# A change to a kernel

A Trainium2 kernel in raw Bass. Each change is traced through the code before it is run; then its result is given, and at the end why.

## The inputs

From the reference program:

~~~python
kernel_name = 'mk_adj_preln_d4_adj_64_060e91'
~~~

The reference program's inputs, by name, type and shape:

~~~text
x: float32 [4096, 64]
adj: float32 [4096, 4096]
L0_gnn_W: float32 [64, 64]
L0_gnn_b: float32 [64]
L0_gnn_scale: float32 []
L0_gnn_Wq: float32 [64, 64]
L0_gnn_bq: float32 [64]
L0_gnn_scale_q: float32 []
L0_gnn_Wk: float32 [64, 64]
L0_gnn_bk: float32 [64]
L0_gnn_scale_k: float32 []
L0_gnn_att_bias: float32 []
L0_gnn_att_scale: float32 []
L1_gnn_weight: float32 [64, 64]
L1_gnn_bias: float32 [64]
L2_gnn_t: float32 [1]
L3_gnn_W: float32 [64, 128]
~~~

## The kernel

This version passes the check below. Parts that the changes do not touch are left out, as marked.

~~~python
from contextlib import ExitStack
import concourse.bass as bass
from concourse import mybir
F32 = mybir.dt.float32
F16 = mybir.dt.float16
BF16 = mybir.dt.bfloat16
F8 = mybir.dt.float8e4
I32 = mybir.dt.int32
I16 = mybir.dt.int16
ALU = mybir.AluOpType
ACT = mybir.ActivationFunctionType
AX = mybir.AxisListType
P = 128
LO = 2.0 ** 11
CUT = 100
BIAS = 127
EPS = 1e-5
TINY = 1e-8
FLT_MAX = 3.4028235e38
RSQRT_SEED = float(0x5F3759DF)
NC_ = P + 2 * 64 + 2
def gnn_program(nc, x_in, adj_in, w0_in, wqk_in, scalars_in, w1_in, w3h_in, w3n_in, consts_in, rank_in, out):
    N, D = x_in.shape
    T = N // P
    CH = 512
    CT = CH // P
    C = N // CH
    HALF = T // 2
    assert D == 64 and T == 32 and C == 8
    ctx = ExitStack()
    with ctx:
        def sb(name, shape, dt):
            return ctx.enter_context(nc.sbuf_tensor(name, shape, dt))
        def sem(name):
            return ctx.enter_context(nc.semaphore(name))
        adj8 = sb("adj8", [P, C, T, CH], F8)
        x = sb("x", [P, T, D], F32)
        feat = sb("feat", [P, T, D], F32)
        keys = sb("keys", [P, 2, N], F16)
        queries = sb("queries", [P, N], F16)
# ... lines 41 to 55 left out
        ident16 = sb("ident16", [P, P], F16)
        rank_w = sb("rank_w", [P, P], BF16)
        carry_w = sb("carry_w", [P, P], BF16)
        st = sb("st", [P, 6, HALF], F32)
        stlq = sb("stlq", [P, 6 * 2 * 16], F32)
        stp = sb("stp", [P, 6, CT], F32)
# ... lines 62 to 65 left out
        GT = HALF
        QT = 8
        turned = scratch[:, 0:4096].rearrange("p (r n) -> p r n", r=2)
        pair_rows = [scratch[:, at:at + 5 * D // 2 * QT].bitcast(F16).rearrange("p (t w) -> p t w", t=QT)
                     for at in (4096, 0)]
        rank_f32 = scratch[:, 4096:4352]
        stl = scratch[:, 5376:5568].rearrange("p (k t) -> p k t", k=6)
        stq = stlq[:, :].rearrange("p (k r t) -> p k r t", k=6, r=2)
        pairs_a = scratch[:, 0:2048].bitcast(F16).rearrange("p (t w) -> p t w", t=T)
        sums = scratch[:, 2048:4096].rearrange("p (r n) -> p r n", r=4)
        ysb = scratch[:, 4096:5120].rearrange("p (r t d) -> p r t d", r=4, t=CT)
        tmp_p = scratch[:, 5120:5632].rearrange("p (r t d) -> p r t d", r=2, t=CT)
        pairs_b = queries[:, :].rearrange("p (t w) -> p t w", t=T)
        rdeg = keys[:, :, :].rearrange("p a n -> p (a n)").bitcast(F32)
        att_bytes = att[:, :, :].rearrange("p r n -> p (r n)")
        NW = 8
        weights = att_bytes[:, 0:NW * CH // 2].bitcast(BF16).rearrange("p (r n) -> p r n", r=NW)
        weight_bits = att_bytes[:, 0:NW * CH // 2].bitcast(I16).rearrange("p (r n) -> p r n", r=NW)
        squares = att_bytes.rearrange("p (r n) -> p r n", r=3)
        qk_rows = squares[:, 2, :].rearrange("p (t w) -> p t w", t=QT)
        tmp_v = att_bytes[:, 2048:2560].rearrange("p (r t d) -> p r t d", r=2, t=CT)
        h_turned = att_bytes[:, 0:2 * CH].rearrange("p (r n) -> p r n", r=2)
        ps = ctx.enter_context(nc.psum_tensor("ps", [P, 8, CH], F32))
        ps_flat = ps[:, :, :].rearrange("p b n -> p (b n)")
        ps16 = ps_flat.bitcast(F16).rearrange("p (b n) -> p b n", b=8)
        x_loaded = [sem(f"x_loaded{g}") for g in range(2)]
        small_loaded = sem("small_loaded")
        scal_loaded = sem("scal_loaded")
        consts_loaded = sem("consts_loaded")
        warmed = sem("warmed")
        adj_loaded = [[sem(f"adj_loaded{c}_{h}") for h in range(2)] for c in range(C)]
        consts_cast = sem("consts_cast")
        ones_set = sem("ones_set")
# ... lines 99 to 108 left out
        qk_factor_pool = sem("qk_factor_pool")
        qk_rows_ready = sem("qk_rows_ready")
        high_ready = sem("high_ready")
        ln_centred = sem("ln_centred")
        h_ready = sem("h_ready")
# ... lines 114 to 123 left out
        pairs_turned = sem("pairs_turned")
        pairs_stored = sem("pairs_stored")
        z_ready = sem("z_ready")
        sig_ready = sem("sig_ready")
        att_ready = sem("att_ready")
        att_used = sem("att_used")
        y_copied = [sem(f"y_copied{l}") for l in range(4)]
# ... lines 131 to 136 left out
        sum_ready = {l: sem(f"sum_ready{l}") for l in (2, 3)}
        sum_copied = [sem(f"sum_copied{l}") for l in range(4)]
        count_ready = sem("count_ready")
        deg_read = sem("deg_read")
        deg_ready = sem("deg_ready")
        y_ready = [sem(f"y_ready{l}") for l in range(4)]
        h3_turned_ps = sem("h3_turned_ps")
        h3_turned_sb = sem("h3_turned_sb")
        out_ready = sem("out_ready")
        out_stored = sem("out_stored")
        def chunk_tiles(c):
            return slice(c * CT, (c + 1) * CT)
        L0_CHUNKS = list(range(C))[::-1]
        STEPS = T // 2
        L0 = [(c, (k + STEPS // 2) % STEPS) for c in L0_CHUNKS for k in range(STEPS)]
        ROUND = C // 2
        L1 = [(r, b, r * ROUND + q) for r in range(2) for b in range(T)[::-1] for q in range(ROUND)]
        OPEN = 6
        QK_POOL = [1, 3]
        BY_DVE = {0: [], 1: [4, 5, 6], 2: [0, 1, 3, 4, 6, 7]}
        BY_POOL = {0: L0_CHUNKS, 1: [0, 1, 2, 3, 7], 2: [2, 5]}
        def wait_updated(eng, layer, chunks):
            for by, done in ((BY_DVE[layer], node_dve[layer]), (BY_POOL[layer], node_pool[layer])):
                last = max([by.index(c) + 1 for c in chunks if c in by], default=0)
                if last:
                    eng.wait_ge(done, last)
        def chain(eng, counter):
            n = [0]
            def do(ins):
                n[0] += 1
                ins.then_inc(counter, 1)
                eng.wait_ge(counter, n[0])
            return do
        def rsqrt(eng, do, y, v, t, vh):
            do(eng.tensor_scalar(y.bitcast(I32), v.bitcast(I32), -0.5, RSQRT_SEED, ALU.mult, ALU.add))
            do(eng.tensor_scalar(vh, v, -0.5, 1.0, ALU.mult, ALU.mult))
            for _ in range(3):
                do(eng.tensor_tensor(t, y, y, ALU.mult))
                do(eng.tensor_tensor(t, t, vh, ALU.mult))
                if eng is gpsimd:
                    do(eng.tensor_scalar(t, t, 1.0, 1.5, ALU.mult, ALU.add))
                    do(eng.tensor_tensor(y, y, t, ALU.mult))
                else:
                    do(eng.scalar_tensor_tensor(y, t, 1.5, y, ALU.add, ALU.mult))
        def lorentz_factor(eng, do, S, scale_times, done):
            scale_times(eng, do, S)
            do(eng.tensor_tensor(S[2], S[0], S[0], ALU.mult))
            do(eng.tensor_scalar(S[2], S[2], 1.0, -1.0, ALU.mult, ALU.add))
            do(eng.tensor_scalar(S[1], S[1], FLT_MAX, TINY, ALU.min, ALU.max))
            do(eng.tensor_tensor(S[1], S[1], S[2], ALU.mult))
            rsqrt(eng, do, S[3], S[1], S[4], S[5])
            eng.tensor_tensor(S[3], S[3], S[2], ALU.mult).then_inc(done, 1)
        def feature_times(eng, do, S):
            do(eng.tensor_scalar(S[0], S[0], exps[:, 0:1], 1.1, ALU.mult, ALU.add))
        def qk_times(eng, do, S):
            times = S[0].rearrange("p (t s) -> p t s", s=2)
            do(eng.tensor_tensor(times, times, exps[:, 1:3].unsqueeze(1).to_broadcast([P, QT, 2]), ALU.mult))
            do(eng.tensor_scalar(S[0], S[0], 1.0, 1.1, ALU.mult, ALU.add))
        def qk_stats(u):
            return [stq[:, k, u % 2, :] for k in range(6)]
        def row_sum(eng, do, total, v, work):
            if eng is not gpsimd:
                do(eng.tensor_reduce(total, v, AX.X, ALU.add))
                return
            width = D // 2
            do(eng.tensor_tensor(work[:, :, 0:width], v[:, :, 0:width], v[:, :, width:D], ALU.add))
            while width > 2:
                width //= 2
                do(eng.tensor_tensor(work[:, :, 0:width], work[:, :, 0:width], work[:, :, width:2 * width], ALU.add))
            do(eng.tensor_tensor(total, work[:, :, 0], work[:, :, 1], ALU.add))
        def spread(v, n):
            return v.unsqueeze(2).to_broadcast([P, v.shape[1], n])
        def node_update(eng, do, layer, c, y, s, tmp, pairs, done):
            on_dve = eng is not gpsimd
            tiles = chunk_tiles(c)
            X, H = x[:, tiles, :], feat[:, tiles, :]
# ... lines 213 to 248 left out
            if on_dve:
                do(eng.scalar_tensor_tensor(h, a, 0.0, spread(s[:, 2], D), ALU.max, ALU.mult))
            else:
                do(eng.tensor_scalar(a, a, FLT_MAX, 0.0, ALU.min, ALU.max))
                do(eng.tensor_tensor(h, a, spread(s[:, 2], D), ALU.mult))
            hi, lo = pairs[:, tiles, 0:D], pairs[:, tiles, D:2 * D]
            do(eng.tensor_scalar(hi, h, 1.0, 1.0, ALU.mult, ALU.mult))
            do(eng.tensor_tensor(a, h, hi, ALU.subtract))
            if layer == 0:
                do(eng.tensor_tensor(X, X, scal[:, 5:5 + D].unsqueeze(1).to_broadcast([P, CT, D]), ALU.add))
            eng.tensor_scalar(lo, a, LO, 1.0, ALU.mult, ALU.mult).then_inc(done, 1)
            eng.wait_ge(done, (BY_DVE if on_dve else BY_POOL)[layer].index(c) + 1)
        gpsimd = nc.gpsimd
        block = ctx.enter_context(nc.Block())
        @block.sync
        def _(sp):
            xr = x_in.rearrange("(t p) d -> p t d", p=P)
            for g in (1, 0):
                sp.dma_start(x[:, g * GT:(g + 1) * GT, :], xr[:, g * GT:(g + 1) * GT, :]).then_inc(x_loaded[g], 16)
            for dst, src in ((w0, w0_in), (wqk, wqk_in), (rank_f32, rank_in), (c1, w1_in),
                             (w3h, w3h_in), (c3, w3n_in)):
                sp.dma_start(dst[:, :], src).then_inc(small_loaded, 16)
            outr = out.rearrange("(t p) d -> p t d", p=P)
            for c in range(C):
                sp.wait_ge(out_ready, c + 1)
                sp.dma_start(outr[:, chunk_tiles(c), :], x[:, chunk_tiles(c), :]).then_inc(out_stored, 16)
            sp.wait_ge(out_stored, 16 * C)
        @block.gpsimd
        def _(pool):
            for c in L0_CHUNKS:
                for h in (1, 0):
                    dst = adj8[:, c, h * HALF:(h + 1) * HALF, :].rearrange("p b n -> p (b n)")
                    src = adj_in[:, c, h * HALF * CH:(h + 1) * HALF * CH]
                    pool.dma_start(dst, src, max_dma_last_dim=2048).then_inc(adj_loaded[c][h], 16)
            assert pool is gpsimd
            do = chain(pool, pool_step)
            pool.wait_ge(exps_ready, 1)
            for u in QK_POOL:
                pool.wait_ge(qk_summed, u + 1)
                lorentz_factor(pool, do, qk_stats(u), qk_times, qk_factor_pool)
            pool.wait_ge(pairs_stored, 3 * T // QT)
            for layer, pairs in ((0, pairs_a), (1, pairs_b), (2, pairs_a)):
                for c in BY_POOL[layer]:
                    n = L0_CHUNKS.index(c) if layer == 0 else c
                    pool.wait_ge(y_copied[layer], n + 1)
                    node_update(pool, do, layer, c, ysb[:, n % 4], stp, tmp_p, pairs, node_pool[layer])
        @block.scalar
        def _(act):
            act.dma_start(scal_row[:, :], scalars_in).then_inc(scal_loaded, 16)
            act.dma_start(consts[:, :], consts_in).then_inc(consts_loaded, 16)
            act.wait_ge(scal_spread, 1)
            act.activation(scal[:, :], ps[:, 7, 0:5 + D], ACT.Copy).then_inc(scal_copied, 1)
            act.wait_ge(scal_copied, 1)
            act.activation(exps[:, :], scal[:, 0:3], ACT.Exp).then_inc(exps_ready, 1)
            act.wait_ge(exps_ready, 1)
            act.activation(warm[:, :], scal[:, 0:1], ACT.Sigmoid).then_inc(warmed, 1)
            for g in range(2):
                act.wait_ge(ln_centred, g + 1)
                for q in range(2):
                    tiles = slice((1 - g) * GT + q * QT, (1 - g) * GT + (q + 1) * QT)
                    act.activation(squares[:, g, q * QT * D:(q + 1) * QT * D].rearrange("p (t d) -> p t d", d=D),
                                   feat[:, tiles, :], ACT.Square).then_inc(ln_squares, 1)
            def turned_to_sb(u, ps_sem, sb_sem):
                act.wait_ge(ps_sem, u + 1)
                act.activation(turned[0:D, u // 2, (u % 2) * QT * P:(u % 2 + 1) * QT * P],
                               ps_flat[0:D, (u % 2) * QT * P:(u % 2 + 1) * QT * P], ACT.Copy).then_inc(sb_sem, 1)
            def lorentz_inputs(view, sq, times, ready, n, acted):
                act.wait_ge(ready, n + 1)
                act.activation(times, view[..., 0], ACT.Sigmoid).then_inc(acted, 1)
                act.activation(sq, view, ACT.Square).then_inc(acted, 1)
            def feat_inputs(g):
                lin = ps_flat[:, (4 + 2 * g) * CH:(6 + 2 * g) * CH].rearrange("p (t d) -> p t d", d=D)
                lorentz_inputs(lin, squares[:, (2 + g) % 3, :].rearrange("p (t d) -> p t d", d=D),
                               stl[:, 0, g * GT:(g + 1) * GT], lin_ready, 2 * g + 1, lin_acted)
            def qk_inputs(u):
                if u >= 2:
                    act.wait_ge(qk_rows_ready, u - 1)
                lin = ps_flat[:, (4 + 2 * (u % 2)) * CH:(6 + 2 * (u % 2)) * CH]
                lorentz_inputs(lin.rearrange("p (t s d) -> p t s d", s=2, d=D),
                               squares[:, (u + 1) % 2, :].rearrange("p (t s d) -> p t s d", s=2, d=D),
                               stq[:, 0, u % 2, :].rearrange("p (t s) -> p t s", s=2),
                               qk_ready, u, qk_acted)
            def high_halves(u):
                act.wait_ge(qk_rows_ready, u + 1)
                if u >= 2:
                    act.wait_ge(pairs_turned, 3 * (u - 1))
                rows = pair_rows[u % 2]
                act.activation(rows[:, :, D:2 * D], qk_rows[:, :, D:2 * D], ACT.Copy).then_inc(high_ready, 1)
                act.activation(rows[:, :, 3 * D:4 * D], qk_rows[:, :, 0:D], ACT.Copy).then_inc(high_ready, 1)
            def store_pairs(u):
                tiles = (1 - u // 2) * GT + u % 2 * QT
                cols = slice(tiles * P, (tiles + QT) * P)
                for m, dst in enumerate((keys[:, 0, cols], keys[:, 1, cols], queries[:, cols])):
                    act.wait_ge(pairs_turned, 3 * u + m + 1)
                    act.activation(dst, ps16[:, m, :], ACT.Copy).then_inc(pairs_stored, 1)
            for u in range(2):
                turned_to_sb(u, h_turned_ps, h_turned_sb)
            feat_inputs(0)
            for u in range(2, 4):
                turned_to_sb(u, h_turned_ps, h_turned_sb)
            feat_inputs(1)
            for u in range(2):
                turned_to_sb(u, f_turned_ps, f_turned_sb)
            qk_inputs(0)
            for u in range(2, 4):
                turned_to_sb(u, f_turned_ps, f_turned_sb)
            qk_inputs(1)
            high_halves(0)
            qk_inputs(2)
            high_halves(1)
            store_pairs(0)
            qk_inputs(3)
            store_pairs(1)
            for u in (2, 3):
                high_halves(u)
                store_pairs(u)
            act.wait_ge(z_params, 1)
            for n in range(len(L0) + 5):
                if n < len(L0):
                    act.wait_ge(z_ready, n + 1)
                    z = ps[:, 2 * (n % 3):2 * (n % 3) + 2, :]
                    act.activation(z, z, ACT.Sigmoid, scale=zscale[:, :], bias=zbias[:, :]).then_inc(sig_ready, 1)
                if n >= STEPS and n % STEPS == 2 or n == len(L0) + 2:
                    i = (n - 3) // STEPS
                    act.wait_ge(att_used, (i + 1) * STEPS)
                    act.activation(sums[:, i % 4, :], ps[:, 6 + i % 2, :], ACT.Copy).then_inc(sum_copied[0], 1)
                if n >= STEPS and n % STEPS == 4 or n == len(L0) + 4:
                    i = (n - 5) // STEPS
                    act.wait_ge(y_ready[0], i + 1)
                    if i >= 4:
                        wait_updated(act, 0, [L0_CHUNKS[i - 4]])
                    act.activation(ysb[:, i % 4], ps[:, 6 + i % 2, 0:CT * D].rearrange("p (t d) -> p t d", d=D),
                                   ACT.Copy).then_inc(y_copied[0], 1)
            for r in range(2):
                for n in range(r * len(L1) // 2, (r + 1) * len(L1) // 2):
                    if n % 2 == 0:
                        act.wait_ge(rank_ready, n + 1)
                        if n >= NW:
                            act.wait_ge(weight_used, n - NW + 1)
                        act.activation(weight_bits[:, n % NW, :], ps[:, L1[n][2] % ROUND, :], ACT.Relu)\
                           .then_inc(weight_act, 1)
                for q in range(ROUND):
                    c = r * ROUND + q
                    act.wait_ge(weight_used, (r + 1) * len(L1) // 2 - ROUND + q + 1)
                    act.activation(sums[:, q, :], ps[:, 4 + q, :], ACT.Copy).then_inc(sum_copied[1], 1)
                for q in range(ROUND):
                    c = r * ROUND + q
                    act.wait_ge(y_ready[1], c + 1)
                    if c < 4:
                        wait_updated(act, 0, L0_CHUNKS[4:])
                    else:
                        wait_updated(act, 1, [c - 4])
                    act.activation(ysb[:, c % 4], ps[:, q, 0:CT * D].rearrange("p (t d) -> p t d", d=D), ACT.Copy).then_inc(y_copied[1], 1)
            for c in range(C):
                act.wait_ge(sum_ready[2], c + 1)
                act.activation(sums[:, c % 4, :], ps[:, c % OPEN, :], ACT.Copy).then_inc(sum_copied[2], 1)
                act.wait_ge(y_ready[2], c + 1)
                if c < 4:
# ... lines 407 to 409 left out
                act.activation(ysb[:, c % 4], ps[:, 6 + c % 2, 0:CT * D].rearrange("p (t d) -> p t d", d=D),
                               ACT.Copy).then_inc(y_copied[2], 1)
            for c in range(C):
                act.wait_ge(h3_turned_ps, c + 1)
                if c >= 2:
                    act.wait_ge(y_ready[3], c - 1)
                act.activation(h_turned[0:D, c % 2, :], ps[0:D, 6, :], ACT.Copy).then_inc(h3_turned_sb, 1)
        @block.tensor
        def _(pe):
            pe.wait_ge(scal_loaded, 16)
            pe.wait_ge(ones_set, 1)
            pe.matmul(ps[:, 7, 0:5 + D], ones_row[:, :], scal_row[:, :], start=True, stop=True).then_inc(scal_spread, 1)
            pe.wait_ge(scal_copied, 1)
            def turn(u, ready, ps_sem, free_sem, n):
                pe.wait_ge(ready, u // 2 + 1)
                if n:
                    pe.wait_ge(free_sem, n)
                for t in range(QT):
                    at = u % 2 * QT + t
                    last = pe.transpose(ps_flat[0:D, at * P:(at + 1) * P], feat[:, (1 - u // 2) * GT + at, :], ident)
                last.then_inc(ps_sem, 1)
            def linear(u):
                pe.wait_ge(h_turned_sb, u + 1)
                for t in range(QT):
                    at = u % 2 * QT + t
                    last = pe.matmul(ps[:, 4 + u, t * D:(t + 1) * D], turned[0:D + 1, u // 2, at * P:(at + 1) * P],
                                     w0[:, :], start=t == 0, stop=True, skip_group_check=True)
                last.then_inc(lin_ready, 1)
            def linear_qk(u):
                pe.wait_ge(f_turned_sb, u + 1)
                if u < 2:
                    pe.wait_ge(feat_ready, u + 1)
                else:
                    pe.wait_ge(qk_rows_ready, u - 1)
                for t in range(QT):
                    b = 4 + 2 * (u % 2) + t // 4
                    last = pe.matmul(ps[:, b, (t % 4) * P:(t % 4 + 1) * P],
                                     turned[0:D + 1, u // 2, (u % 2 * QT + t) * P:(u % 2 * QT + t + 1) * P],
                                     wqk[:, :], start=t % 4 == 0, stop=True, skip_group_check=True)
                last.then_inc(qk_ready, 1)
            def turn_pairs(u):
                pe.wait_ge(qk_pairs, u + 1)
                if u == 0:
                    pe.wait_ge(f_turned_sb, 4)
                for m, at in enumerate((D, 0, 3 * D)):
                    if u:
                        pe.wait_ge(pairs_stored, 3 * (u - 1) + m + 1)
                    for t in range(QT):
                        last = pe.transpose(ps16[:, m, t * P:(t + 1) * P], pair_rows[u % 2][:, t, at:at + P], ident16[:, :])
                    last.then_inc(pairs_turned, 1)
            pe.wait_ge(consts_loaded, 16)
            turn(0, h_ready, h_turned_ps, None, 0)
            turn(1, h_ready, h_turned_ps, None, 0)
            pe.wait_ge(small_loaded, 16 * 6)
            pe.wait_ge(ones_set, 3)
            linear(0)
            linear(1)
            turn(2, h_ready, h_turned_ps, h_turned_sb, 1)
# ... lines 468 to 470 left out
            turn(0, feat_ready, f_turned_ps, h_turned_sb, 3)
            turn(1, feat_ready, f_turned_ps, h_turned_sb, 4)
            linear_qk(0)
            turn(2, feat_ready, f_turned_ps, f_turned_sb, 1)
            turn(3, feat_ready, f_turned_ps, f_turned_sb, 2)
            linear_qk(1)
            linear_qk(2)
            turn_pairs(0)
            linear_qk(3)
            for u in (1, 2, 3):
                turn_pairs(u)
            def combine(layer, c, slot, bank):
                pe.wait_ge(sum_copied[layer], c + 1)
                for t in range(CT):
                    y = ps[:, bank, t * D:(t + 1) * D]
                    w = {0: both, 1: c1[:, :], 2: c2, 3: c3[:, :]}[layer]
                    last = pe.matmul(y, sums[:, slot, t * P:(t + 1) * P], w, start=t == 0, stop=layer != 3,
                                     skip_group_check=True)
                    if layer == 3:
                        last = pe.matmul(y, h_turned[0:D, c % 2, t * P:(t + 1) * P], w3h[:, :], start=False,
                                         stop=True, skip_group_check=True)
                last.then_inc(y_ready[layer], 1)
            LAG = 2
            for n in range(len(L0) + LAG + 4):
                if n < len(L0):
                    c, k = L0[n]
                    if n == 0:
                        pe.wait_ge(pairs_stored, 3 * T // QT)
                    if n >= 3:
                        pe.wait_ge(att_ready, n - 2)
                    for h in range(2):
                        z = ps[:, 2 * (n % 3) + h, :]
                        j = slice((2 * k + h) * P, (2 * k + h + 1) * P)
                        q = queries[:, c * CH:(c + 1) * CH]
                        pe.matmul(z, keys[:, 0, j], q, start=True, stop=False)
                        last = pe.matmul(z, keys[:, 1, j], q, start=False, stop=True)
                    last.then_inc(z_ready, 1)
                if LAG <= n < len(L0) + LAG:
                    m = n - LAG
                    c, k = L0[m]
                    i, first = m // STEPS, m % STEPS == 0
                    if first and i >= 2:
                        pe.wait_ge(y_copied[0], i - 1)
                    pe.wait_ge(att_ready, m + 1)
                    for h in range(2):
                        last = pe.matmul(ps[h * D:(h + 1) * D, 6 + i % 2, :], feat[:, 2 * k + h, :],
                                         att[:, m % 3, h * CH:(h + 1) * CH], start=first,
                                         stop=m % STEPS == STEPS - 1)
                    last.then_inc(att_used, 1)
                if n >= STEPS + LAG + 3 and (n - LAG - 3) % STEPS == 0 or n == len(L0) + LAG + 3:
                    combine(0, (n - LAG - 3) // STEPS - 1, ((n - LAG - 3) // STEPS - 1) % 4,
                            6 + ((n - LAG - 3) // STEPS - 1) % 2)
            pe.wait_ge(consts_cast, 5)
            HALF1 = len(L1) // 2
            for r in range(2):
                for s in range(HALF1 + LAG):
                    if s < HALF1:
# ... lines 528 to 530 left out
                        if r == 0 and s == 0:
                            pe.wait_ge(att_ready, len(L0))
                        if r == 1 and s < ROUND:
                            pe.wait_ge(y_copied[1], s + 1)
                        pe.matmul(ps[:, q, :], rank_w[:, :], adj8[:, c, b, :], start=b == T - 1, stop=True,
                                  skip_group_check=True).then_inc(rank_ready, 1)
                    if s >= LAG:
# ... lines 538 to 540 left out
                        if n % 2 == 0:
                            pe.wait_ge(weight_act, n // 2 + 1)
                        else:
                            pe.wait_ge(weight_dve, n // 2 + 1)
                        last = pe.matmul(ps[:, q, :], carry_w[:, :], adj8[:, c, b, :], start=False, stop=True,
                                         skip_group_check=True)
                        if b == 0:
                            last.then_inc(count_ready, 1)
                        if r == 0 and b % CT == CT - 1:
                            wait_updated(pe, 0, [b // CT])
                        if r == 0 and b == T - 1:
                            pe.wait_ge(y_copied[0], C)
                        if r == 1 and b == T - 1:
                            pe.wait_ge(sum_copied[1], ROUND)
                        last = pe.matmul(ps[:, 4 + q, :], pairs_a[:, b, :], weights[:, n % NW, :], start=b == T - 1,
                                         stop=b == 0)
                        last.then_inc(weight_used, 1)
                for q in range(ROUND):
                    if q == 0:
                        pe.wait_ge(deg_read, r * ROUND + ROUND)
                    combine(1, r * ROUND + q, q, q)
            def aggregate(layer, pairs, c, blocks, first, final):
                for b in blocks:
                    last = pe.matmul(ps[:, c % OPEN, :], pairs[:, b, :], adj8[:, c, b, :],
                                     start=first and b == blocks[0], stop=final and b == blocks[-1])
                if final:
                    last.then_inc(sum_ready[layer], 1)
            def chunk_blocks(a, b):
                return list(range(a * CT, b * CT))
            for layer, pairs in ((2, pairs_b), (3, pairs_a)):
                segments = [(0, 4), (4, 5), (5, 6), (6, 7), (7, 8)] if layer == 2 else \
                    [(0, 2), (2, 3), (3, 4), (4, 5), (5, 6), (6, 7), (7, 8)]
                for a, b in segments[:-1]:
                    wait_updated(pe, layer - 1, range(a, b))
                    for c in range(OPEN):
                        if a == 0 and layer == 2:
                            pe.wait_ge(y_copied[1], C)
                        if a == 0 and layer == 3:
                            pe.wait_ge(sum_copied[2], c + 1 + (OPEN if c < C - OPEN else 0))
                        aggregate(layer, pairs, c, chunk_blocks(a, b), a == 0, False)
                a, b = segments[-1]
                wait_updated(pe, layer - 1, range(a, b))
                for c in range(C + 1):
                    if c < OPEN:
                        aggregate(layer, pairs, c, chunk_blocks(a, b), False, True)
                    elif c < C:
                        pe.wait_ge(sum_copied[layer], c - OPEN + 1)
                        aggregate(layer, pairs, c, chunk_blocks(0, b), True, True)
                    if layer == 3 and c < C:
# ... lines 590 to 593 left out
                        for t in range(CT):
                            last = pe.transpose(ps[0:D, 6, t * P:(t + 1) * P], feat[:, c * CT + t, :], ident)
                        last.then_inc(h3_turned_ps, 1)
                    if c >= 1:
                        m = c - 1
# ... lines 599 to 606 left out
        def _(dve):
# ... lines 608 to 611 left out
            def rows_of(g):
                tiles = slice((1 - g) * GT, (2 - g) * GT)
                return x[:, tiles, :], feat[:, tiles, :]
            def x_sum(g):
                dve.wait_ge(x_loaded[1 - g], 16)
                do(dve.tensor_reduce(stl[:, g, 0:GT], rows_of(g)[0], AX.X, ALU.add))
            def centre(g):
                X, H = rows_of(g)
                dve.scalar_tensor_tensor(H, spread(stl[:, g, 0:GT], D), -1.0 / D, X, ALU.mult, ALU.add)\
                   .then_inc(ln_centred, 1)
            def variance(g):
                dve.wait_ge(ln_squares, 2 * g + 2)
                sq = squares[:, g, :].rearrange("p (t d) -> p t d", d=D)
                do(dve.tensor_reduce(st[:, 2, :], sq, AX.X, ALU.add))
                do(dve.tensor_scalar(st[:, 2, :], st[:, 2, :], 1.0 / D, EPS, ALU.mult, ALU.add))
            def normalise(g):
                rsqrt(dve, do, st[:, 3, :], st[:, 2, :], st[:, 4, :], st[:, 5, :])
                H = rows_of(g)[1]
                dve.wait_ge(ln_centred, g + 1)
                dve.scalar_tensor_tensor(H, H, 0.0, spread(st[:, 3, :], D), ALU.max, ALU.mult)\
                   .then_inc(h_ready, 1)
# ... lines 633 to 646 left out
            dve.wait_ge(consts_loaded, 16)
            dve.tensor_copy(ident16[:, :], ident).then_inc(consts_cast, 1)
            dve.tensor_copy(rank_w[:, :], rank_f32[:, 0:P]).then_inc(consts_cast, 1)
            dve.tensor_copy(carry_w[:, :], rank_f32[:, P:2 * P]).then_inc(consts_cast, 1)
            dve.tensor_scalar(c1[:, :], c1[:, :], hilo1, None, ALU.mult).then_inc(consts_cast, 1)
            dve.tensor_scalar(c3[:, :], c3[:, :], hilo3, None, ALU.mult).then_inc(consts_cast, 1)
            def feature_stats(g):
                return [stl[:, k, g * GT:(g + 1) * GT] for k in range(6)]
            def sum_squares(g):
                sq = squares[:, (2 + g) % 3, :].rearrange("p (t d) -> p t d", d=D)
                dve.wait_ge(lin_acted, 2 * g + 2)
                do(dve.tensor_reduce(feature_stats(g)[1], sq[:, :, 1:D], AX.X, ALU.add))
                lorentz_factor(dve, do, feature_stats(g), feature_times, lin_factor)
                dve.wait_ge(lin_factor, g + 1)
            def features(g):
                lin = ps_flat[:, (4 + 2 * g) * CH:(6 + 2 * g) * CH].rearrange("p (t d) -> p t d", d=D)
                F = feat[:, (1 - g) * GT:(2 - g) * GT, :]
                dve.wait_ge(h_turned_ps, 2 * g + 2)
                do(dve.tensor_tensor(F, lin, spread(stl[:, 3, g * GT:(g + 1) * GT], D), ALU.mult))
                dve.tensor_copy(F[:, :, 0], stl[:, 0, g * GT:(g + 1) * GT]).then_inc(feat_ready, 1)
            def qk_sum_squares(u):
                sq = squares[:, (u + 1) % 2, :].rearrange("p (t s d) -> p t s d", s=2, d=D)
                dve.wait_ge(qk_acted, 2 * u + 2)
                dve.tensor_reduce(stq[:, 1, u % 2, :].rearrange("p (t s) -> p t s", s=2), sq[:, :, :, 1:D],
                                  AX.X, ALU.add).then_inc(qk_summed, 1)
            def queries_keys(u):
                lin = ps_flat[:, (4 + 2 * (u % 2)) * CH:(6 + 2 * (u % 2)) * CH]\
                    .rearrange("p (t s d) -> p t s d", s=2, d=D)
                times, factors = (stq[:, k, u % 2, :].rearrange("p (t s) -> p t s", s=2) for k in (0, 3))
                rows = qk_rows.rearrange("p t (s d) -> p t s d", s=2)
                if u in QK_POOL:
                    dve.wait_ge(qk_factor_pool, QK_POOL.index(u) + 1)
                else:
                    lorentz_factor(dve, do, qk_stats(u), qk_times, qk_factor_dve)
                    dve.wait_ge(qk_factor_dve, u // 2 + 1)
                do(dve.tensor_tensor(rows, lin, factors.unsqueeze(3).to_broadcast([P, QT, 2, D]), ALU.mult))
                do(dve.tensor_scalar(rows[:, :, 0, 0], times[:, :, 0], -1.0, None, ALU.mult))
                dve.tensor_copy(rows[:, :, 1, 0], times[:, :, 1]).then_inc(qk_rows_ready, 1)
            def low_halves(u):
                klo, khi, klo2, qhi, qlo = (pair_rows[u % 2][:, :, m * D:(m + 1) * D] for m in range(5))
                dve.wait_ge(high_ready, 2 * u + 2)
                do(dve.tensor_tensor(klo, qk_rows[:, :, D:2 * D], khi, ALU.subtract))
                do(dve.tensor_tensor(qlo, qk_rows[:, :, 0:D], qhi, ALU.subtract))
                dve.tensor_copy(klo2, klo).then_inc(qk_pairs, 1)
            for g in range(2):
                sum_squares(g)
                features(g)
            qk_sum_squares(0)
            queries_keys(0)
            qk_sum_squares(1)
            low_halves(0)
            qk_sum_squares(2)
            queries_keys(1)
            low_halves(1)
            queries_keys(2)
            qk_sum_squares(3)
            low_halves(2)
            queries_keys(3)
            low_halves(3)
            for n, (c, k) in enumerate(L0):
                dve.wait_ge(sig_ready, n + 1)
                if n < 2 * STEPS or k % (STEPS // 2) == 0:
                    dve.wait_ge(adj_loaded[c][1 if 2 * k >= HALF else 0], 16)
                if n >= 3:
                    dve.wait_ge(att_used, n - 2)
                dve.tensor_tensor(att[:, n % 3, :].rearrange("p (h i) -> p h i", h=2),
                                  ps[:, 2 * (n % 3):2 * (n % 3) + 2, :],
                                  adj8[:, c, 2 * k:2 * k + 2, :], ALU.mult).then_inc(att_ready, 1)
            for r in range(2):
                for n in range(r * len(L1) // 2, (r + 1) * len(L1) // 2):
                    if n % 2 == 1:
                        dve.wait_ge(rank_ready, n + 1)
                        if n >= NW:
                            dve.wait_ge(weight_used, n - NW + 1)
                        dve.tensor_scalar(weight_bits[:, n % NW, :], ps[:, L1[n][2] % ROUND, :], 0.0, None, ALU.max)\
                           .then_inc(weight_dve, 1)
                        if r == 1:
                            w = ROUND * CH // (len(L1) // 4)
                            at = (n - len(L1) // 2) // 2 * w
                            dve.wait_ge(deg_read, ROUND)
                            dve.reciprocal(rdeg[:, at:at + w], rdeg[:, at:at + w]).then_inc(deg_ready, 1)
                for q in range(ROUND):
                    c = r * ROUND + q
                    dve.wait_ge(count_ready, c + 1)
                    dve.tensor_scalar(rdeg[:, c * CH:(c + 1) * CH], ps[:, q, :], -1.0 / P, 1.0, ALU.mult, ALU.max)\
                       .then_inc(deg_read, 1)
            for layer, pairs in ((1, pairs_b), (2, pairs_a)):
# ... lines 734 to 736 left out
            SLICES = len(L1) // 4
            for c in range(C + 1):
                if c < C:
                    dve.wait_ge(deg_ready, SLICES + max(0, c - ROUND + 1))
                    dve.wait_ge(sum_ready[3], c + 1)
                    if c == 0:
# ... lines 743 to 745 left out
                    dve.tensor_tensor(sums[:, c % 4, :], ps[:, c % OPEN, :], rdeg[:, c * CH:(c + 1) * CH], ALU.mult)\
                       .then_inc(sum_copied[3], 1)
                    if c < ROUND:
                        at = (c + ROUND) * CH
                        dve.reciprocal(rdeg[:, at:at + CH], rdeg[:, at:at + CH]).then_inc(deg_ready, 1)
                if c >= 1:
                    m = c - 1
                    dve.wait_ge(y_ready[3], m + 1)
                    X = x[:, chunk_tiles(m), :]
                    dve.scalar_tensor_tensor(X, ps[:, 7, 0:CT * D].rearrange("p (t d) -> p t d", d=D), 0.0, X,
                                             ALU.max, ALU.add).then_inc(out_ready, 1)
def kernel(**inputs):
    import numpy as np
# ... lines 759 to 761 left out
    N, D = a["x"].shape
    T, C = N // 128, 8
# ... lines 764 to 790 left out
    args = [nc.dram_tensor(k, v.shape, mybir.dt.from_np(v.dtype), kind="ExternalInput").ap()
            for k, v in arrays.items()]
    out = nc.dram_tensor("out", (N, D), F32, kind="ExternalOutput").ap()
# ... lines 794 to 797 left out
~~~

## The check

Each version is built for the chip and then run in the instruction-level simulator with its race detector on. The run must end, and the outputs must be finite and agree with the reference within bounds. A version can fail by a data race, a semaphore race, a deadlock, NaN or inf, wrong values, a read of memory that it has not written, or a refusal by the build. The simulator fills memory that was never written with NaN and refuses most reads of bytes that still belong to an earlier tile.

## Change 1, to the kernel above

~~~diff
--- before.py
+++ after.py
@@ -81,8 +81,11 @@
         NW = 8
         weights = att_bytes[:, 0:NW * CH // 2].bitcast(BF16).rearrange("p (r n) -> p r n", r=NW)
         weight_bits = att_bytes[:, 0:NW * CH // 2].bitcast(I16).rearrange("p (r n) -> p r n", r=NW)
-        squares = att_bytes.rearrange("p (r n) -> p r n", r=3)
-        qk_rows = squares[:, 2, :].rearrange("p (t w) -> p t w", t=QT)
+        LATE = 2
+        late = adj8[:, 0:LATE, :, :].rearrange("p c b n -> p (c b n)").bitcast(F32)\
+            .rearrange("p (r n) -> p r n", n=QT * P)
+        squares = late[:, 0:3, :]
+        qk_rows = [late[:, 3 + r, :].rearrange("p (t w) -> p t w", t=QT) for r in range(2)]
         tmp_v = att_bytes[:, 2048:2560].rearrange("p (r t d) -> p r t d", r=2, t=CT)
         h_turned = att_bytes[:, 0:2 * CH].rearrange("p (r n) -> p r n", r=2)
         ps = ctx.enter_context(nc.psum_tensor("ps", [P, 8, CH], F32))
@@ -148,7 +151,13 @@
             return slice(c * CT, (c + 1) * CT)
         L0_CHUNKS = list(range(C))[::-1]
         STEPS = T // 2
+        WIDE = STEPS + 2
+        A_IN3, A_H2, A_S2, A_H3, A_S3 = 0, 0, [1, 2, 3], 4, [5, 6, 7]
+        V_L2, V_SQ3, V_Q3, V_L3 = 0, 1, 3, 4
+        P_T2, P_T3 = [2, 3, 4], [6, 7, 8]
         L0 = [(c, (k + STEPS // 2) % STEPS) for c in L0_CHUNKS for k in range(STEPS)]
+        Z_BANK = [(0, 4)[n % 2] if n < WIDE else (0, 4, 2)[(n - WIDE) % 3] for n in range(len(L0))]
+        SUM_BANK = [2] + [6 + i % 2 for i in range(1, C)]
         ROUND = C // 2
         L1 = [(r, b, r * ROUND + q) for r in range(2) for b in range(T)[::-1] for q in range(ROUND)]
         OPEN = 6
@@ -275,11 +284,13 @@
             sp.wait_ge(out_stored, 16 * C)
         @block.gpsimd
         def _(pool):
-            for c in L0_CHUNKS:
-                for h in (1, 0):
-                    dst = adj8[:, c, h * HALF:(h + 1) * HALF, :].rearrange("p b n -> p (b n)")
-                    src = adj_in[:, c, h * HALF * CH:(h + 1) * HALF * CH]
-                    pool.dma_start(dst, src, max_dma_last_dim=2048).then_inc(adj_loaded[c][h], 16)
+            def load(chunks):
+                for c in chunks:
+                    for h in (1, 0):
+                        dst = adj8[:, c, h * HALF:(h + 1) * HALF, :].rearrange("p b n -> p (b n)")
+                        src = adj_in[:, c, h * HALF * CH:(h + 1) * HALF * CH]
+                        pool.dma_start(dst, src, max_dma_last_dim=2048).then_inc(adj_loaded[c][h], 16)
+            load(L0_CHUNKS[:-LATE])
             assert pool is gpsimd
             do = chain(pool, pool_step)
             pool.wait_ge(exps_ready, 1)
@@ -287,6 +298,7 @@
                 pool.wait_ge(qk_summed, u + 1)
                 lorentz_factor(pool, do, qk_stats(u), qk_times, qk_factor_pool)
             pool.wait_ge(pairs_stored, 3 * T // QT)
+            load(L0_CHUNKS[-LATE:])
             for layer, pairs in ((0, pairs_a), (1, pairs_b), (2, pairs_a)):
                 for c in BY_POOL[layer]:
                     n = L0_CHUNKS.index(c) if layer == 0 else c
@@ -333,14 +345,15 @@
                 if u >= 2:
                     act.wait_ge(pairs_turned, 3 * (u - 1))
                 rows = pair_rows[u % 2]
-                act.activation(rows[:, :, D:2 * D], qk_rows[:, :, D:2 * D], ACT.Copy).then_inc(high_ready, 1)
-                act.activation(rows[:, :, 3 * D:4 * D], qk_rows[:, :, 0:D], ACT.Copy).then_inc(high_ready, 1)
-            def store_pairs(u):
+                act.activation(rows[:, :, D:2 * D], qk_rows[u % 2][:, :, D:2 * D], ACT.Copy).then_inc(high_ready, 1)
+                act.activation(rows[:, :, 3 * D:4 * D], qk_rows[u % 2][:, :, 0:D], ACT.Copy).then_inc(high_ready, 1)
+            def store_pairs(u, pieces=(0, 1, 2)):
                 tiles = (1 - u // 2) * GT + u % 2 * QT
                 cols = slice(tiles * P, (tiles + QT) * P)
-                for m, dst in enumerate((keys[:, 0, cols], keys[:, 1, cols], queries[:, cols])):
+                for m in pieces:
+                    dst = (keys[:, 0, cols], keys[:, 1, cols], queries[:, cols])[m]
                     act.wait_ge(pairs_turned, 3 * u + m + 1)
-                    act.activation(dst, ps16[:, m, :], ACT.Copy).then_inc(pairs_stored, 1)
+                    act.activation(dst, ps16[:, m if u < 2 else 3, :], ACT.Copy).then_inc(pairs_stored, 1)
             for u in range(2):
                 turned_to_sb(u, h_turned_ps, h_turned_sb)
             feat_inputs(0)
@@ -355,23 +368,29 @@
             qk_inputs(1)
             high_halves(0)
             qk_inputs(2)
+            store_pairs(0)
             high_halves(1)
-            store_pairs(0)
-            qk_inputs(3)
             store_pairs(1)
-            for u in (2, 3):
-                high_halves(u)
-                store_pairs(u)
             act.wait_ge(z_params, 1)
             for n in range(len(L0) + 5):
                 if n < len(L0):
                     act.wait_ge(z_ready, n + 1)
-                    z = ps[:, 2 * (n % 3):2 * (n % 3) + 2, :]
+                    z = ps[:, Z_BANK[n]:Z_BANK[n] + 2, :]
                     act.activation(z, z, ACT.Sigmoid, scale=zscale[:, :], bias=zbias[:, :]).then_inc(sig_ready, 1)
+                if n == A_IN3:
+                    qk_inputs(3)
+                if n == A_H2:
+                    high_halves(2)
+                if n in A_S2:
+                    store_pairs(2, [A_S2.index(n)])
+                if n == A_H3:
+                    high_halves(3)
+                if n in A_S3:
+                    store_pairs(3, [A_S3.index(n)])
                 if n >= STEPS and n % STEPS == 2 or n == len(L0) + 2:
                     i = (n - 3) // STEPS
                     act.wait_ge(att_used, (i + 1) * STEPS)
-                    act.activation(sums[:, i % 4, :], ps[:, 6 + i % 2, :], ACT.Copy).then_inc(sum_copied[0], 1)
+                    act.activation(sums[:, i % 4, :], ps[:, SUM_BANK[i], :], ACT.Copy).then_inc(sum_copied[0], 1)
                 if n >= STEPS and n % STEPS == 4 or n == len(L0) + 4:
                     i = (n - 5) // STEPS
                     act.wait_ge(y_ready[0], i + 1)
@@ -447,15 +466,17 @@
                                      turned[0:D + 1, u // 2, (u % 2 * QT + t) * P:(u % 2 * QT + t + 1) * P],
                                      wqk[:, :], start=t % 4 == 0, stop=True, skip_group_check=True)
                 last.then_inc(qk_ready, 1)
-            def turn_pairs(u):
+            def turn_pairs(u, pieces=(0, 1, 2)):
                 pe.wait_ge(qk_pairs, u + 1)
                 if u == 0:
                     pe.wait_ge(f_turned_sb, 4)
-                for m, at in enumerate((D, 0, 3 * D)):
+                for m in pieces:
                     if u:
-                        pe.wait_ge(pairs_stored, 3 * (u - 1) + m + 1)
+                        pe.wait_ge(pairs_stored, 3 * u + m if u >= 2 else m + 1)
+                    at = (D, 0, 3 * D)[m]
                     for t in range(QT):
-                        last = pe.transpose(ps16[:, m, t * P:(t + 1) * P], pair_rows[u % 2][:, t, at:at + P], ident16[:, :])
+                        last = pe.transpose(ps16[:, m if u < 2 else 3, t * P:(t + 1) * P],
+                                            pair_rows[u % 2][:, t, at:at + P], ident16[:, :])
                     last.then_inc(pairs_turned, 1)
             pe.wait_ge(consts_loaded, 16)
             turn(0, h_ready, h_turned_ps, None, 0)
@@ -477,8 +498,7 @@
             linear_qk(2)
             turn_pairs(0)
             linear_qk(3)
-            for u in (1, 2, 3):
-                turn_pairs(u)
+            turn_pairs(1)
             def combine(layer, c, slot, bank):
                 pe.wait_ge(sum_copied[layer], c + 1)
                 for t in range(CT):
@@ -495,16 +515,26 @@
                 if n < len(L0):
                     c, k = L0[n]
                     if n == 0:
-                        pe.wait_ge(pairs_stored, 3 * T // QT)
-                    if n >= 3:
-                        pe.wait_ge(att_ready, n - 2)
+                        pe.wait_ge(pairs_stored, 3 * 2)
+                    elif n == 1:
+                        pe.wait_ge(qk_rows_ready, 3)
+                    elif Z_BANK[n] not in Z_BANK[:n]:
+                        pe.wait_ge(sum_copied[0], 1)
+                    else:
+                        pe.wait_ge(att_ready, max(m for m in range(n) if Z_BANK[m] == Z_BANK[n]) + 1)
+                    if n == STEPS // 2:
+                        pe.wait_ge(pairs_stored, 3 * 4)
                     for h in range(2):
-                        z = ps[:, 2 * (n % 3) + h, :]
+                        z = ps[:, Z_BANK[n] + h, :]
                         j = slice((2 * k + h) * P, (2 * k + h + 1) * P)
                         q = queries[:, c * CH:(c + 1) * CH]
                         pe.matmul(z, keys[:, 0, j], q, start=True, stop=False)
                         last = pe.matmul(z, keys[:, 1, j], q, start=False, stop=True)
                     last.then_inc(z_ready, 1)
+                if n in P_T2:
+                    turn_pairs(2, [P_T2.index(n)])
+                if n in P_T3:
+                    turn_pairs(3, [P_T3.index(n)])
                 if LAG <= n < len(L0) + LAG:
                     m = n - LAG
                     c, k = L0[m]
@@ -513,7 +543,7 @@
                         pe.wait_ge(y_copied[0], i - 1)
                     pe.wait_ge(att_ready, m + 1)
                     for h in range(2):
-                        last = pe.matmul(ps[h * D:(h + 1) * D, 6 + i % 2, :], feat[:, 2 * k + h, :],
+                        last = pe.matmul(ps[h * D:(h + 1) * D, SUM_BANK[i], :], feat[:, 2 * k + h, :],
                                          att[:, m % 3, h * CH:(h + 1) * CH], start=first,
                                          stop=m % STEPS == STEPS - 1)
                     last.then_inc(att_used, 1)
@@ -673,7 +703,7 @@
                 lin = ps_flat[:, (4 + 2 * (u % 2)) * CH:(6 + 2 * (u % 2)) * CH]\
                     .rearrange("p (t s d) -> p t s d", s=2, d=D)
                 times, factors = (stq[:, k, u % 2, :].rearrange("p (t s) -> p t s", s=2) for k in (0, 3))
-                rows = qk_rows.rearrange("p t (s d) -> p t s d", s=2)
+                rows = qk_rows[u % 2].rearrange("p t (s d) -> p t s d", s=2)
                 if u in QK_POOL:
                     dve.wait_ge(qk_factor_pool, QK_POOL.index(u) + 1)
                 else:
@@ -685,8 +715,8 @@
             def low_halves(u):
                 klo, khi, klo2, qhi, qlo = (pair_rows[u % 2][:, :, m * D:(m + 1) * D] for m in range(5))
                 dve.wait_ge(high_ready, 2 * u + 2)
-                do(dve.tensor_tensor(klo, qk_rows[:, :, D:2 * D], khi, ALU.subtract))
-                do(dve.tensor_tensor(qlo, qk_rows[:, :, 0:D], qhi, ALU.subtract))
+                do(dve.tensor_tensor(klo, qk_rows[u % 2][:, :, D:2 * D], khi, ALU.subtract))
+                do(dve.tensor_tensor(qlo, qk_rows[u % 2][:, :, 0:D], qhi, ALU.subtract))
                 dve.tensor_copy(klo2, klo).then_inc(qk_pairs, 1)
             for g in range(2):
                 sum_squares(g)
@@ -699,10 +729,6 @@
             queries_keys(1)
             low_halves(1)
             queries_keys(2)
-            qk_sum_squares(3)
-            low_halves(2)
-            queries_keys(3)
-            low_halves(3)
             for n, (c, k) in enumerate(L0):
                 dve.wait_ge(sig_ready, n + 1)
                 if n < 2 * STEPS or k % (STEPS // 2) == 0:
@@ -710,8 +736,16 @@
                 if n >= 3:
                     dve.wait_ge(att_used, n - 2)
                 dve.tensor_tensor(att[:, n % 3, :].rearrange("p (h i) -> p h i", h=2),
-                                  ps[:, 2 * (n % 3):2 * (n % 3) + 2, :],
+                                  ps[:, Z_BANK[n]:Z_BANK[n] + 2, :],
                                   adj8[:, c, 2 * k:2 * k + 2, :], ALU.mult).then_inc(att_ready, 1)
+                if n == V_L2:
+                    low_halves(2)
+                if n == V_SQ3:
+                    qk_sum_squares(3)
+                if n == V_Q3:
+                    queries_keys(3)
+                if n == V_L3:
+                    low_halves(3)
             for r in range(2):
                 for n in range(r * len(L1) // 2, (r + 1) * len(L1) // 2):
                     if n % 2 == 1:
~~~

### Trace

1. The diff, hunk by hunk:
- `squares` (3 rows) and `qk_rows` (2 rows) move from `att` to `late`, a float32 view of adj8 chunks 0 and 1.
- New constants: `WIDE`=18, the ACT, DVE and PE slot numbers, `Z_BANK`, `SUM_BANK`.
- Pool loads chunks 7..2 first, and chunks 1, 0 after `pairs_stored` 12.
- ACT: `high_halves` uses `qk_rows[u % 2]`; `store_pairs` takes pieces and reads PSUM bank 3 for u>=2; the u=2,3 work and `qk_inputs(3)` move into the L0 loop; sum copies read `SUM_BANK[i]`.
- PE: `turn_pairs` takes pieces, with bank 3 and new `pairs_stored` thresholds for u>=2; u=2,3 move into the L0 loop; z waits are rewritten; sums use `SUM_BANK`.
- DVE: `qk_rows[u % 2]`; the last four calls move into the loop; `att` reads `Z_BANK`.

2. Shapes. adj8 holds 32*512 = 16384 bytes per chunk per partition. Two chunks are 32768 bytes, or 8192 float32, or 8 rows of `QT * P` = 1024. Rows 0-2 are squares and 3-4 are qk_rows. In bounds, and no allocation grows. All are SBUF operands for ACT and DVE, at 4-byte aligned starts.

3. Do the late DMAs overwrite live squares or qk rows? `load(L0_CHUNKS[-LATE:])` follows `pool.wait_ge(pairs_stored, 3 * T // QT)` = 12. The twelfth store follows transpose piece 12, hence `qk_pairs` 4, hence `low_halves(3)`, the last reader. `qk_sum_squares(3)` is earlier on DVE and is covered by `qk_summed`. Chunks 7..2 do not overlap rows of chunks 0 and 1. Closed for memory.

4. Row reuse. `queries_keys(2)` rewrites qk row 0 after `low_halves(0)`, which waited `high_ready` 2, so ACT had read it. `queries_keys(3)` rewrites row 1 after `low_halves(1)` and `high_ready` 4. `qk_inputs(2)` rewrites squares row 1 after `qk_rows_ready` 1; `qk_inputs(3)` rewrites row 0 after `qk_rows_ready` 2. These counts follow the previous sum readers on DVE. stq parity 1 has the same guard.

5. Prelude on the queues. ACT runs qk_inputs(2), store_pairs(0), high_halves(1), store_pairs(1). PE runs linear_qk(2), turn_pairs(0), linear_qk(3), turn_pairs(1). turn_pairs(0) needs `qk_pairs` 1, given by DVE after `high_ready` 2. linear_qk(3) needs `qk_rows_ready` 2, whose DVE predecessor needs `qk_acted` 6 from qk_inputs(2). turn_pairs(1) needs stores 1..3. All are available: `pairs_stored` reaches 6.

6. Do new PSUM banks collide? z0 uses 0,1 after stored 6. z1 uses 4,5 after `qk_rows_ready` 3, when ACT and DVE have read linear_qk(2). SUM_BANK[0]=2 had its last reader in store 6. Bank 3 has its last turned reader covered by `f_turned_sb` 4. z20 is the first in banks 2,3 and waits `sum_copied[0]` 1; ACT reaches that at its n=18, needing only z_ready 19 and att_used 16 (PE n=17). z18 waits att_ready 17, z19 waits 18, z21 waits 19. combine(0) writes bank 6 at PE n=21, after DVE finished queries_keys(3), and sums i=2 wait `y_copied[0]` 1. No conflict found. The Trainium skill's PSUM page asks for guarding per bank, and these waits do so.

7. Key availability: chunk 7, n=0..7, uses k=8..15, tiles 16..31, stored by u=0,1. Queries of chunk 7 are tiles 28..31, from u=1. At n=8, k=0 needs tiles 0 and 1 from u=2; the wait there is `if n == STEPS // 2: pe.wait_ge(pairs_stored, 3 * 4)`.

8. L0 slots, first trips. ACT n=0: sigmoid, qk_inputs(3), high_halves(2), giving `high_ready` 6. DVE n=0: att 0, low_halves(2), `qk_pairs` 3. PE n=1 needs rows 3. PE n=2: att_ready 1, z2, then turn_pairs(2,[0]) waits `pairs_stored` 3*2+0=6 and gives `pairs_turned` 7. ACT n=1 stores it: stored 7. PE n=3: att_ready 2, wait stored 7, turned 8; ACT n=2 stored 8. PE n=4: att_ready 3, wait stored 8, turned 9; ACT n=3 stored 9. Each sigmoid precedes the store in its ACT trip, so DVE is not held. Closed for u=2.

9. u=3. DVE n=1 gives `qk_summed` 4, pool gives factor 2, DVE n=3 gives `qk_rows_ready` 4. ACT n=4 high_halves(3) needs rows 4 and turned 6, giving `high_ready` 8. DVE n=4 gives `qk_pairs` 4. PE n=5 needs att_ready 4. PE n=6: att_ready 5, turn_pairs(3,[0]) waits stored 9, turned 10. ACT n=5 waits turned 10, then stored 10. PE n=7: att_ready 6, waits stored 10, turned 11. ACT n=6 stored 11.

10. Does the twelfth piece arrive before PE needs it? `P_T3` ends in 8, so turn_pairs(3,[2]) is issued in PE trip n=8. In that trip the order is: wait att_ready 7 (last bank 0 user is 6), then `pe.wait_ge(pairs_stored, 3 * 4)`, then the z matmuls, then `if n in P_T3`. Eleven stores exist. The twelfth is ACT n=7, `store_pairs(3, [2])`, waiting `pairs_turned` 3*3+2+1 = 12. `pairs_turned` stands at 11: six from u=0,1, three from u=2, two from u=3. The twelfth increment belongs to the transpose after PE's own wait.

11. Could another increment fill either count? `pairs_stored` is raised only by store_pairs, 12 pieces in total, and `pairs_turned` only by turn_pairs, 12 in total. PE waits for ACT's twelfth store and ACT waits for PE's twelfth transpose. Both semaphores are tied to in-order streams, so no other path frees them. DVE then stops for want of sigmoids (ACT cannot pass n=7), and Pool stops at `pairs_stored` 12, so chunks 1 and 0 never load.

12. The omitted lines (the z_params setter, parts of node_update and kernel) cannot add a pair store inside the printed loops. No race was found in the accesses before this point. The cycle is met on every schedule at PE n=8 of the first L0 chunk; later code is never reached. The forecast is a hang in which PE waits for stored 12 and ACT for turned 12.

Verdict before the run: it deadlocks (chance of passing: 2 in 100).

### Result

The version deadlocked.

~~~text
DeadlockException: Deadlock detected!
simulate(): machine quiescent with 25 timeline(s) still parked — deadlock:
  core 0 I-177: parked on SemWait { wait: SyncWait { sync_type: semaphore, id: 150, ant_name: Some("pairs_stored"), wait_mode: sem_ge_imm, wait_value: Some(12), wait_reg: None }, receive_overhead_ns: 8 }
  core 0 I-1870: parked on SemWait { wait: SyncWait { sync_type: semaphore, id: 149, ant_name: Some("pairs_turned"), wait_mode: sem_ge_imm, wait_value: Some(12), wait_reg: None }, receive_overhead_ns: 8 }
[cut]
~~~

## Trying a fix

Step 10 found it: I-177 is PE's `pairs_stored` 12 wait at n=8, I-1870 ACT's `pairs_turned` 12 wait at n=7. The message is cut. Piece 12 must be turned before PE's wait; shifting `P_T3` one trip earlier suffices and keeps the late load gated.

~~~diff
--- before.py
+++ after.py
@@ -155,5 +155,5 @@
         A_IN3, A_H2, A_S2, A_H3, A_S3 = 0, 0, [1, 2, 3], 4, [5, 6, 7]
         V_L2, V_SQ3, V_Q3, V_L3 = 0, 1, 3, 4
-        P_T2, P_T3 = [2, 3, 4], [6, 7, 8]
+        P_T2, P_T3 = [2, 3, 4], [5, 6, 7]
         L0 = [(c, (k + STEPS // 2) % STEPS) for c in L0_CHUNKS for k in range(STEPS)]
         Z_BANK = [(0, 4)[n % 2] if n < WIDE else (0, 4, 2)[(n - WIDE) % 3] for n in range(len(L0))]
~~~

PE trips 5, 6 and 7 now wait for stores 9, 10 and 11, given in ACT trips 3, 5 and 6, so transpose 12 precedes the wait at n=8. The new risk is `qk_pairs` 4 at PE n=5: DVE n=4 supplies it, needing z4 and `att_used` 2, both earlier. Bank 3 keeps its guards. What remains is a fault in later bank use or the late loads that the hang concealed. Chance of passing: 88 in 100.

The patched version passed the check.

The try misreads I-177. The tensor block is written after the scalar block, so a wait of PE would be numbered above ACT's I-1870. The low number fits the wait `pool.wait_ge(pairs_stored, 3 * T // QT)` on Pool, which step 11 also leaves parked. PE's own wait is not in the printed lines; that it is parked follows from the code.

The run confirms that the twelfth transpose now comes before PE's wait, and that no second fault was hidden behind the hang; the patched version was not run on a chip. The patch cures the fault and keeps the interleaving, though piece 0 of u=3 now makes PE wait in trip 5 for `qk_pairs` 4. "Piece 12 must be turned before PE's wait" holds only while that wait asks for 12 at n=8: k=0..3 need tiles 0..7 from u=2, so 9 there and 12 at n=12 was another place to mend (not run).

## Why change 1 failed

An engine meets its waits in written order. A wait whose last counted increment can only follow from a later instruction of the same stream is therefore never met. That it applies here comes from the code, where nothing else raises either counter.

Before the change every `turn_pairs` call stood ahead of the L0 loop, so the wait for all stores at n=0 had its transposes behind it.

A chip would hang too (not run): the Trainium skill's page on debugging hangs names an unsatisfiable set of semaphore waits as a cause.

The trace in hindsight. The forecast of the trace was right. Steps 10 and 11 decided it, and both hold: step 10 placed PE's wait against the later transpose of the same trip, and step 11 ruled out any other increment.

Step 3 closes the late loads through a twelfth store that the failing version never makes, so it applies only to a version that gets past trip 8. The patched version does, and its pass bears out step 3 there, as it does the bank accesses that step 6 clears and the failing run did not reach.

The `z_params` setter is left out. The printed lines, ACT's wait and Pool's, fit the cycle without it, and the patched version got past that wait.

To carry over. When work is interleaved into a loop by trip number, place each producer's trip against every wait on its engine, including a wait earlier in the same trip, and count whether that wait needs an increment that the later item must lead to.
